# Splitting the last expert unit, its down projection and the last output store into two token halves across two PSUM banks

A Trainium2 kernel in raw Bass, reviewed for correctness before it was run.

## The reference

~~~python
import numpy as np
import jax
import jax.numpy as jnp
def _softmax(x, axis=-1):
    return jax.nn.softmax(x, axis=axis)
def _gelu(x):
    return jax.nn.gelu(x, approximate=True)
def _silu(x):
    return jax.nn.silu(x)
def _sigmoid(x):
    return jax.nn.sigmoid(x)
def _layernorm(x, axis=-1, eps=1e-05):
    m = jnp.mean(x, axis=axis, keepdims=True)
    v = jnp.var(x, axis=axis, keepdims=True)
    return (x - m) / jnp.sqrt(v + eps)
def _scatter_add(tgt, idx, src, axis=0):
    return tgt.at[idx].add(src)
def _segment_sum(src, seg, n):
    return jax.ops.segment_sum(src, seg, n)
kernel_name = 'mk_xattn_ffn_d1_seqx_r8_74af0e'
def setup_inputs(seed: int=0):
    np.random.seed(seed)
    _w = jnp.asarray
    def _rec_inputs():
        import jax
        import jax.numpy as jnp
        _rk = jax.random.key(seed)
        x = -0.000125 + 0.9999 * jax.random.normal(jax.random.fold_in(_rk, 1), (4, 512, 128), jnp.float32)
        _lenS = 512 - jax.random.randint(jax.random.fold_in(_rk, 7), (4,), 0, max(1, 512 // 4) + 1, jnp.int32)
        _lenS2 = 77 - jax.random.randint(jax.random.fold_in(_rk, 8), (4,), 0, max(1, 77 // 4) + 1, jnp.int32)
        _ctx_768P = jax.random.normal(jax.random.fold_in(_rk, 11), (4, 16, 96), jnp.float32)
        _ctx_768c = jax.random.dirichlet(jax.random.fold_in(_rk, 511), 0.3 * jnp.ones((16,), jnp.float32), (4, 77))
        _ctx_768t = jnp.einsum('bsk,bkd->bsd', _ctx_768c, _ctx_768P)
        _ctx_768t = _ctx_768t * jax.lax.rsqrt(jnp.mean(jnp.square(_ctx_768t)) + 1e-12) * 0.953939
        ctx_768 = 0.00272024 + 0.999456 * (_ctx_768t + 0.3 * jax.random.normal(jax.random.fold_in(_rk, 611), (4, 77, 96), jnp.float32))
        return (x, ctx_768)
    x, ctx_768 = _rec_inputs()
    def _L0_xattn_setup():
        import jax, jax.numpy as jnp
        import numpy as np
        N_HEADS = 16
        DIM_EMBED = 128
        DIM_CROSS = 96
        DIM_HEAD = DIM_EMBED // N_HEADS
        key = jax.random.key(seed)
        ks = jax.random.split(key, 10)
        B, Sq, Sk = (8, 512, 77)
        s_e = 1.0 / np.sqrt(DIM_EMBED)
        s_c = 1.0 / np.sqrt(DIM_CROSS)
        return {'x': jax.random.normal(ks[0], (B, Sq, DIM_EMBED), jnp.float32), 'y': jax.random.normal(ks[1], (B, Sk, DIM_CROSS), jnp.float32), 'wq': jax.random.normal(ks[2], (DIM_EMBED, DIM_EMBED), jnp.float32) * s_e, 'bq': jax.random.normal(ks[3], (DIM_EMBED,), jnp.float32) * 0.01, 'wk': jax.random.normal(ks[4], (DIM_CROSS, DIM_EMBED), jnp.float32) * s_c, 'bk': jax.random.normal(ks[5], (DIM_EMBED,), jnp.float32) * 0.01, 'wv': jax.random.normal(ks[6], (DIM_CROSS, DIM_EMBED), jnp.float32) * s_c, 'bv': jax.random.normal(ks[7], (DIM_EMBED,), jnp.float32) * 0.01, 'wo': jax.random.normal(ks[8], (DIM_EMBED, DIM_EMBED), jnp.float32) * s_e, 'bo': jax.random.normal(ks[9], (DIM_EMBED,), jnp.float32) * 0.01}
    _L0_xattn_all = _L0_xattn_setup()
    _L0_xattn_in = {k: v for k, v in _L0_xattn_all.items() if k in ('wq', 'bq', 'wk', 'bk', 'wv', 'bv', 'wo', 'bo')}
    del _L0_xattn_all
    def _L0_ffn_setup():
        import jax, jax.numpy as jnp
        import numpy as np
        DIM = 128
        EXPERT_DIM = 64
        N_EXPERTS = 16
        TOPK = 2
        SHARED_HIDDEN = EXPERT_DIM * TOPK
        B, T = (4, 128)
        def _moe_forward(x, router_w, router_bias, up_proj, gate_proj, down_proj, sh_gate, sh_up, sh_down):
            Bb, Tt, D = x.shape
            flat = x.reshape(Bb * Tt, D)
            N = flat.shape[0]
            logits = flat @ router_w.T
            topk_scores, topk_idx = jax.lax.top_k(logits + router_bias, TOPK)
            topk_scores = jax.nn.softmax(topk_scores, axis=-1)
            combine = jnp.zeros((N, N_EXPERTS), flat.dtype)
            combine = combine.at[jnp.arange(N)[:, None], topk_idx].add(topk_scores)
            up_all = jnp.einsum('nd,kde->nke', flat, up_proj)
            gate_all = jnp.einsum('nd,kde->nke', flat, gate_proj)
            hidden = jax.nn.silu(gate_all) * up_all
            down_all = jnp.einsum('nke,ked->nkd', hidden, down_proj)
            out = jnp.einsum('nk,nkd->nd', combine, down_all)
            sh_hidden = jax.nn.silu(flat @ sh_gate.T) * (flat @ sh_up.T)
            out = out + sh_hidden @ sh_down.T
            return out.reshape(Bb, Tt, D)
        key = jax.random.key(seed)
        ks = jax.random.split(key, 9)
        std = 0.02
        return {'x': jax.random.normal(ks[0], (B, T, DIM), jnp.float32), 'router_w': jax.random.normal(ks[1], (N_EXPERTS, DIM), jnp.float32) * std, 'router_bias': jnp.zeros((N_EXPERTS,), jnp.float32), 'up_proj': jax.random.normal(ks[2], (N_EXPERTS, DIM, EXPERT_DIM), jnp.float32) * std, 'gate_proj': jax.random.normal(ks[3], (N_EXPERTS, DIM, EXPERT_DIM), jnp.float32) * std, 'down_proj': jax.random.normal(ks[4], (N_EXPERTS, EXPERT_DIM, DIM), jnp.float32) * std, 'sh_gate': jax.random.normal(ks[5], (SHARED_HIDDEN, DIM), jnp.float32) * std, 'sh_up': jax.random.normal(ks[6], (SHARED_HIDDEN, DIM), jnp.float32) * std, 'sh_down': jax.random.normal(ks[7], (DIM, SHARED_HIDDEN), jnp.float32) * std}
    _L0_ffn_all = _L0_ffn_setup()
    _L0_ffn_in = {k: v for k, v in _L0_ffn_all.items() if k in ('router_w', 'router_bias', 'up_proj', 'gate_proj', 'down_proj', 'sh_gate', 'sh_up', 'sh_down')}
    del _L0_ffn_all
    return {'x': x, 'ctx_768': ctx_768, 'L0_xattn_wq': _L0_xattn_in['wq'], 'L0_xattn_bq': _L0_xattn_in['bq'], 'L0_xattn_wk': _L0_xattn_in['wk'], 'L0_xattn_bk': _L0_xattn_in['bk'], 'L0_xattn_wv': _L0_xattn_in['wv'], 'L0_xattn_bv': _L0_xattn_in['bv'], 'L0_xattn_wo': _L0_xattn_in['wo'], 'L0_xattn_bo': _L0_xattn_in['bo'], 'L0_ffn_router_w': _L0_ffn_in['router_w'], 'L0_ffn_router_bias': _L0_ffn_in['router_bias'], 'L0_ffn_up_proj': _L0_ffn_in['up_proj'], 'L0_ffn_gate_proj': _L0_ffn_in['gate_proj'], 'L0_ffn_down_proj': _L0_ffn_in['down_proj'], 'L0_ffn_sh_gate': _L0_ffn_in['sh_gate'], 'L0_ffn_sh_up': _L0_ffn_in['sh_up'], 'L0_ffn_sh_down': _L0_ffn_in['sh_down']}
def reference(x, ctx_768, L0_xattn_wq, L0_xattn_bq, L0_xattn_wk, L0_xattn_bk, L0_xattn_wv, L0_xattn_bv, L0_xattn_wo, L0_xattn_bo, L0_ffn_router_w, L0_ffn_router_bias, L0_ffn_up_proj, L0_ffn_gate_proj, L0_ffn_down_proj, L0_ffn_sh_gate, L0_ffn_sh_up, L0_ffn_sh_down):
    import jax
    import jax.numpy as jnp
    def _L0_xattn_ref(x, y, wq, bq, wk, bk, wv, bv, wo, bo):
        import jax, jax.numpy as jnp
        import numpy as np
        N_HEADS = 16
        DIM_EMBED = 128
        DIM_CROSS = 96
        DIM_HEAD = DIM_EMBED // N_HEADS
        B, Sq, E = x.shape
        H, D = (N_HEADS, DIM_HEAD)
        q = (x @ wq + bq).reshape(B, Sq, H, D).transpose(0, 2, 1, 3)
        k = (y @ wk + bk).reshape(B, -1, H, D).transpose(0, 2, 1, 3)
        v = (y @ wv + bv).reshape(B, -1, H, D).transpose(0, 2, 1, 3)
        scores = jnp.einsum('bhqd,bhkd->bhqk', q, k) / jnp.sqrt(jnp.asarray(D, x.dtype))
        attn = jax.nn.softmax(scores, axis=-1)
        out = jnp.einsum('bhqk,bhkd->bhqd', attn, v)
        out = out.transpose(0, 2, 1, 3).reshape(B, Sq, E)
        return out @ wo + bo
    def _L0_ffn_ref(x, router_w, router_bias, up_proj, gate_proj, down_proj, sh_gate, sh_up, sh_down):
        import jax, jax.numpy as jnp
        import numpy as np
        DIM = 128
        EXPERT_DIM = 64
        N_EXPERTS = 16
        TOPK = 2
        SHARED_HIDDEN = EXPERT_DIM * TOPK
        B, T = (4, 128)
        def _moe_forward(x, router_w, router_bias, up_proj, gate_proj, down_proj, sh_gate, sh_up, sh_down):
            Bb, Tt, D = x.shape
            flat = x.reshape(Bb * Tt, D)
            N = flat.shape[0]
            logits = flat @ router_w.T
            topk_scores, topk_idx = jax.lax.top_k(logits + router_bias, TOPK)
            topk_scores = jax.nn.softmax(topk_scores, axis=-1)
            combine = jnp.zeros((N, N_EXPERTS), flat.dtype)
            combine = combine.at[jnp.arange(N)[:, None], topk_idx].add(topk_scores)
            up_all = jnp.einsum('nd,kde->nke', flat, up_proj)
            gate_all = jnp.einsum('nd,kde->nke', flat, gate_proj)
            hidden = jax.nn.silu(gate_all) * up_all
            down_all = jnp.einsum('nke,ked->nkd', hidden, down_proj)
            out = jnp.einsum('nk,nkd->nd', combine, down_all)
            sh_hidden = jax.nn.silu(flat @ sh_gate.T) * (flat @ sh_up.T)
            out = out + sh_hidden @ sh_down.T
            return out.reshape(Bb, Tt, D)
        return _moe_forward(x, router_w, router_bias, up_proj, gate_proj, down_proj, sh_gate, sh_up, sh_down)
    x = x + _L0_xattn_ref(_layernorm(x, axis=-1), ctx_768, L0_xattn_wq, L0_xattn_bq, L0_xattn_wk, L0_xattn_bk, L0_xattn_wv, L0_xattn_bv, L0_xattn_wo, L0_xattn_bo)
    x = x + _L0_ffn_ref(_layernorm(x, axis=-1), L0_ffn_router_w, L0_ffn_router_bias, L0_ffn_up_proj, L0_ffn_gate_proj, L0_ffn_down_proj, L0_ffn_sh_gate, L0_ffn_sh_up, L0_ffn_sh_down)
    return x
_drawn_inputs = setup_inputs
def setup_inputs(seed=0):
    import zlib
    import numpy as np
    out = dict(_drawn_inputs(seed))
    spreads = {'L0_ffn_router_bias': (0.0, 0.8)}
    factors = {'L0_xattn_bq': 8.0,
     'L0_xattn_bk': 8.0,
     'L0_xattn_bv': 6.443,
     'L0_xattn_bo': 5.852,
     'L0_ffn_router_w': 8.0,
     'L0_ffn_up_proj': 8.0,
     'L0_ffn_gate_proj': 8.0,
     'L0_ffn_down_proj': 8.0,
     'L0_ffn_sh_gate': 8.0,
     'L0_ffn_sh_up': 8.0,
     'L0_ffn_sh_down': 8.0}
    for name, (base, spread) in spreads.items():
        noise = np.random.default_rng([zlib.crc32(name.encode()), seed]).standard_normal(out[name].shape)
        drawn = base * np.exp(spread * noise) if base else spread * noise
        out[name] = jnp.asarray(drawn.astype(out[name].dtype))
    for name, factor in factors.items():
        out[name] = (out[name] * factor).astype(out[name].dtype)
    return out
~~~

## The kernel before

This version passed the check below.

Parts that the change does not touch are left out, as marked.

~~~python
from contextlib import ExitStack
import concourse.bass as bass
from concourse import mybir
F32 = mybir.dt.float32
F32R = mybir.dt.float32r
U32 = mybir.dt.uint32
ALU = mybir.AluOpType
ACT = mybir.ActivationFunctionType
AX = mybir.AxisListType
P = 128
QUAD = 32
EPS = 1e-5
def build(nc, x, ctx_t, wq, bq, wk, wv, wo, bo, router_t, router_bias, up, gate, down,
          sh_gate_t, sh_up_t, sh_down_t, consts, v_mask_c, out):
    B, S, D = x.shape
    H, HD = 16, D // 16
    G, HG = 4, 4
    SK = ctx_t.shape[2]
    C1 = ctx_t.shape[0]
    GK = HG * SK
    KC = [(0, 104), (104, 206), (206, 308)]
    NJ = len(KC)
    T = S // P
    E, _, F = up.shape
    NP = E // 2
    NU = NP + 1
    SCALE = float(HD) ** -0.5
    assert D == P and GK == KC[-1][1] and 2 * F == P and HG * HD == QUAD
    ctx = ExitStack()
    with ctx:
        def sb(name, shape, dt=F32):
            return ctx.enter_context(nc.sbuf_tensor(name, shape, dt))
        def sem(name):
            return ctx.enter_context(nc.semaphore(name))
        x_sb = sb("x_sb", [P, B, T, D])
        x_bo = sb("x_bo", [P, B, T, D])
        x2 = sb("x2", [P, B, T, D])
        ctx_sb = sb("ctx_sb", [C1, B, SK])
        ctx_rep = sb("ctx_rep", [C1, B, HG, SK])
# ... lines 40 to 55 left out
        rb_sb = sb("rb_sb", [P, E])
        wg_sb = sb("wg_sb", [P, NU, P])
        wu_sb = sb("wu_sb", [P, NU, P])
        wg_hi = sb("wg_hi", [P, NU, P], F32R)
        wg_lo = sb("wg_lo", [P, NU, P], F32R)
        wu_hi = sb("wu_hi", [P, NU, P], F32R)
        wu_lo = sb("wu_lo", [P, NU, P], F32R)
        wd_sb = sb("wd_sb", [P, NU, D])
        sel = sb("sel", [P, E, F], F32R)
        k_st = sb("k_st", [P, G, B * SK], F32R)
# ... lines 66 to 83 left out
        att_t = sb("att_t", [P, S])
        x2t_hi = sb("x2t_hi", [P, B * S], F32R)
        x2t_lo = sb("x2t_lo", [P, B * S], F32R)
        logits = sb("logits", [P, T, E])
        top_v = sb("top_v", [P, T, 8])
        top_i = sb("top_i", [P, T, 8], U32)
        top_f = sb("top_f", [P, T, 2])
        gap = sb("gap", [P, T])
        gap_exp = sb("gap_exp", [P, T])
        gap_sum = sb("gap_sum", [P, T])
        top_w = sb("top_w", [P, T, 2])
        picked = sb("picked", [P, T, 2, E])
        combine = sb("combine", [P, T, E])
        comb_st = sb("comb_st", [P, T, P], F32R)
        comb_t = sb("comb_t", [P, B * S], F32R)
        silu = sb("silu", [P, 2, S])
        hid_u = sb("hid_u", [P, 2, S])
        hid = sb("hid", [P, 3, S])
        y_sb = sb("y_sb", [P, 2, T, D])
        banks = [ctx.enter_context(nc.psum_tensor(f"bank{i}", [P, 512], F32)) for i in range(8)]
        po, pd = banks[6], banks[7]
        acc = pd
        names = ("consts", "v_mask", "ctx", "wk", "wv", "wq", "bq", "wo", "bo", "rw", "rb", "wgu", "wd")
        ld = {n: sem(f"ld_{n}") for n in names}
        ld_x = [sem(f"ld_x{b}") for b in range(B)]
        bank_ready = [sem(f"bank{k}_ready") for k in range(6)]
        dve_step = sem("dve_step")
        var_ready = [sem("var1_ready"), sem("var2_ready")]
        rstd_ready = [sem("rstd1_ready"), sem("rstd2_ready")]
        picked_ready = sem("picked_ready")
        zeroed = sem("zeroed")
        ctx_rep_ready = sem("ctx_rep_ready")
        wq_split = sem("wq_split")
        rw_split = sem("rw_split")
        k_hi_ready = sem("k_hi_ready")
        k_st_ready = sem("k_st_ready")
        k_bd_ready = sem("k_bd_ready")
        v_bd_ready = sem("v_bd_ready")
        stats_ready = [sem("stats1_ready"), sem("stats2_ready")]
        xn_ready = [sem("xn1_ready"), sem("xn2_ready")]
        x_bo_ready = sem("x_bo_ready")
        xt_hi_ready = sem("xt_hi_ready")
        xt_lo_ready = sem("xt_lo_ready")
# ... lines 127 to 136 left out
        inv_t_ready = sem("inv_t_ready")
        att_ready = sem("att_ready")
        x2_ready = sem("x2_ready")
        x2t_hi_ready = sem("x2t_hi_ready")
# ... lines 141 to 149 left out
        silu_done = sem("silu_done")
        hid_u_done = sem("hid_u_done")
        hid_ready = sem("hid_ready")
        down_done = sem("down_done")
        y_ready = sem("y_ready")
        out_done = [sem("out_done_even"), sem("out_done_odd")]
        def projections(b):
            return [("norm", b, 0), ("xt", b, 0)] + [("q", b, g) for g in range(G)]
        def maxima(b):
            return [("sq", b, m) for m in range(T * G)]
        def place_maxima(b):
            return [("place_max", b, 0), ("max", b, 0)]
        def attention(b):
            steps = []
            for m in range(NJ * G):
                steps.append(("st", b, m))
                if m in (6, 10):
                    steps.append(("weigh", b, (m - 6) // G))
            return steps + [("weigh", b, NJ - 1), ("den_copy", b, 0)]
        def output(b):
            return [("den", b, 0), ("inv", b, 0), ("wo", b, 0), ("norm2", b, 0), ("x2t", b, 0), ("router", b, 0),
                    ("route", b, 0)]
        def combination(b):
            return [("gap_exp", b, 0), ("combine", b, 0), ("comb", b, 0)]
        def experts(n):
            steps = [("unit", n, 0)]
            for p in range(1, NU):
                steps += [("unit", n, p), ("down", n, p - 1)]
            return steps + [("down", n, NU - 1)]
        def weave(*tracks):
            placed = [(a + (z - a) * k / len(steps), n, step)
                      for n, (a, z, steps) in enumerate(tracks) for k, step in enumerate(steps)]
            return [step for _, _, step in sorted(placed, key=lambda x: x[:2])]
        PLAN = projections(0)[:1] + weave((0, 1, [("k", g, 0) for g in range(G)]), (.6, 1.3, projections(0)[1:2] + [("moments", 1, 0), ("k_bd", 0, 0)] + projections(0)[2:]))
        PLAN += weave((0, 1, maxima(0)), (0.0, 0.4, [("ctx_rep", b, 0) for b in range(B)]), (.3, .4, [("k_bd", 1, 0)]), (0, 1.2, projections(1)))
# ... lines 185 to 196 left out
        SINGLE = ("k", "v", "xt", "q", "max", "den", "inv", "wo", "x2t", "router", "comb", "sq", "st")
# ... lines 198 to 200 left out
        for kind, b, g in PLAN:
            for use in ([("gate", b, g), ("up", b, g), ("spread", b, g)][:3 if g > 0 else 2] if kind == "unit" else
                        [(kind, b, g)] if kind in SINGLE else []):
                k = len(uses) % 6
                before[use] = last_on[k]
                last_on[k] = use
                filled[k] += 1
                bank_of[use], count_of[use] = k, filled[k]
                uses.append(use)
        def bank(*use):
            return banks[bank_of[use]]
        def filled_by(*use):
            return bank_ready[bank_of[use]], count_of[use]
        def released(kind, b, g):
            if kind == "up":
                return (hid_u_done, b * NP + g) if g > 0 else (hid_ready, b * NU + 1)
            return {"k": (k_st_ready, b + 1), "v": (v_bd_ready, b + 1), "comb": (comb_t_ready, b + 1),
                    "den": (den_inv_ready, b + 1), "xt": (xt_lo_ready, b + 1), "q": (q_lo_ready, b * G + g + 1),
                    "inv": (inv_t_ready, b + 1), "wo": (x2_ready, b + 1), "x2t": (x2t_lo_ready, b + 1),
                    "max": (q_max_ready, (b + 1) * G), "router": (router_read, b + 1),
                    "sq": (max_done, b * T * G + g + 1), "st": (exp_done, b * NJ * G + g + 1),
                    "gate": (silu_done, b * NU + g + 1), "spread": (hid_ready, b * NU + g + 1)}[kind]
        weighed_before = {n: sum(1 for s in PLAN[:PLAN.index(("down", n, 0))] if s[0] == "den_copy")
                          for n in range(B)}
        stored_before = {b: sum(1 for s in PLAN[:PLAN.index(("weigh", b, 0))] if s[0] == "store")
                         for b in range(B)}
        def quads(g):
            return [a for a in range(4) if a != g]
        block = ctx.enter_context(nc.Block())
        @block.sync
        def _(sp):
            sp.dma_start(ctx_sb[:], ctx_t).then_inc(ld["ctx"], 16)
            sp.dma_start(wk_sb[:], wk).then_inc(ld["wk"], 16)
            sp.dma_start(cst[:], consts).then_inc(ld["consts"], 16)
            sp.dma_start(bq_sb[:], bq).then_inc(ld["bq"], 16)
            sp.dma_start(wv_sb[:], wv).then_inc(ld["wv"], 16)
            sp.dma_start(v_mask[:], v_mask_c).then_inc(ld["v_mask"], 16)
            for b in range(1, B):
                sp.dma_start(x_sb[:, b], x[b].rearrange("(t p) d -> p t d", p=P)).then_inc(ld_x[b], 16)
            sp.dma_start(bo_sb[:], bo.partition_broadcast(P)).then_inc(ld["bo"], 16)
            sp.dma_start(wo_sb[:], wo).then_inc(ld["wo"], 16)
            sp.dma_start(rw_sb[:], router_t).then_inc(ld["rw"], 16)
            sp.dma_start(rb_sb[:], router_bias.partition_broadcast(P)).then_inc(ld["rb"], 16)
            sp.dma_start(wg_sb[:, 1:NU, :].rearrange("p n (a f) -> p (n a) f", a=2),
                         gate.rearrange("e d f -> d e f")).then_inc(ld["wgu"], 16)
            sp.dma_start(wg_sb[:, 0, :], sh_gate_t).then_inc(ld["wgu"], 16)
            sp.dma_start(wu_sb[:, 1:NU, :].rearrange("p n (a f) -> p (n a) f", a=2),
                         up.rearrange("e d f -> d e f")).then_inc(ld["wgu"], 16)
            sp.dma_start(wu_sb[:, 0, :], sh_up_t).then_inc(ld["wgu"], 16)
            sp.dma_start(wd_sb[:, 1:NU, :], down.rearrange("(n a) f d -> (a f) n d", a=2)).then_inc(ld["wd"], 16)
            sp.dma_start(wd_sb[:, 0, :], sh_down_t).then_inc(ld["wd"], 16)
            for n in range(B):
                sp.wait_ge(y_ready, n + 1)
                sp.dma_start(out[n].rearrange("(t p) d -> p t d", p=P), y_sb[:, n % 2])\
                    .then_inc(out_done[n % 2], 16)
            sp.wait_ge(out_done[0], 16 * (B // 2))
            sp.wait_ge(out_done[1], 16 * (B // 2))
        @block.gpsimd
        def _(pool):
            def inverse_root(which, n):
                pool.wait_ge(stats_ready[which], n + 1)
                nc.gpsimd.tensor_scalar(var_eps[:, which], mean_var[:, which, :, 1], EPS, None, ALU.add)\
                    .then_inc(var_ready[which], 1)
                pool.wait_ge(var_ready[which], n + 1)
                nc.gpsimd.tensor_tensor(rstd[:, which], var_eps[:, which], minus_half[:], ALU.pow)\
                    .then_inc(rstd_ready[which], 1)
            def expand_k(b):
                for g in range(G):
                    if b == 0:
                        pool.wait_ge(k_st_ready, g + 1)
                    keys = k_st[:, g, b * SK:(b + 1) * SK].bitcast(F32)
                    nc.gpsimd.tensor_tensor(
                        k_bd[:, g, b].rearrange("p (h k) -> p h k", h=HG),
                        keys.unsqueeze(1).to_broadcast([P, HG, SK]),
                        k_mask[:, g].unsqueeze(2).to_broadcast([P, HG, SK]), ALU.mult).then_inc(k_bd_ready, 1)
            def add_bo(b):
                pool.wait_ge(ld_x[b], 16)
                nc.gpsimd.tensor_tensor(x_bo[:, b], x_sb[:, b], bo_sb[:].unsqueeze(1).to_broadcast([P, T, D]),
                                        ALU.add).then_inc(x_bo_ready, 1)
            nc.gpsimd.memset(minus_half[:], -0.5).then_inc(zeroed, 1)
            nc.gpsimd.memset(max_st[:].bitcast(F32), 0.0).then_inc(zeroed, 1)
# ... lines 282 to 309 left out
        def _(act):
            def copy_bank(dst, *use, done):
                act.wait_ge(*filled_by(*use))
                nc.scalar.activation(dst, bank(*use)[:, 0:dst.shape[-1]], ACT.Copy).then_inc(done, 1)
            act.dma_start(x_sb[:, 0], x[0].rearrange("(t p) d -> p t d", p=P)).then_inc(ld_x[0], 16)
            act.dma_start(wq_sb[:], wq).then_inc(ld["wq"], 16)
            for kind, b, g in PLAN:
# ... lines 317 to 320 left out
                elif kind == "q":
                    act.wait_ge(*filled_by("q", b, g))
                    if b == 0:
                        act.wait_ge(ld["bq"], 16)
                    nc.scalar.activation(q_st[:, b % 2, g], bank("q", b, g)[:, 0:S], ACT.Identity,
                                         bias=bq_sb[:, g:g + 1]).then_inc(q_hi_ready, 1)
                elif kind == "ctx_rep":
                    nc.scalar.activation(ctx_rep[:, b], ctx_sb[:, b].unsqueeze(1).to_broadcast([C1, HG, SK]),
                                         ACT.Copy).then_inc(ctx_rep_ready, 1)
                elif kind == "max":
                    act.wait_ge(*filled_by("max", b, 0))
                    for g in range(G):
                        a = slice(QUAD * g, QUAD * (g + 1))
                        nc.scalar.activation(q_st[a, b % 2, g], bank("max", b, 0)[a, 0:S], ACT.Copy)\
                            .then_inc(q_max_ready, 1)
                elif kind == "st":
                    e = b * NJ * G + g
                    rows = KC[g // G][1] - KC[g // G][0]
                    act.wait_ge(*filled_by("st", b, g))
                    if e >= 8:
                        act.wait_ge(pv_done, (e - 8) // G + 1)
                    nc.scalar.activation(probs[0:rows, e % 8], bank("st", b, g)[0:rows, :], ACT.Exp,
                                         scale=SCALE).then_inc(exp_done, 1)
                elif kind == "den_copy":
                    act.wait_ge(pv_done, NJ * (b + 1))
                    if b > 0:
                        act.wait_ge(*filled_by("den", b - 1, 0))
                    nc.scalar.activation(den_sb[:], pd[:], ACT.Copy).then_inc(den_copied, 1)
                elif kind == "inv":
                    copy_bank(inv_t[:], "inv", b, 0, done=inv_t_ready)
# ... lines 351 to 362 left out
                elif kind == "unit":
                    u = b * NU + g
                    act.wait_ge(*filled_by("gate", b, g))
                    if u >= 2:
                        act.wait_ge(*released("up", *divmod(u - 2, NU)))
                    nc.scalar.activation(silu[:, u % 2], bank("gate", b, g)[:], ACT.Silu).then_inc(silu_done, 1)
        @block.vector
        def _(dve):
            steps = [0]
            def chain(ins):
                ins.then_inc(dve_step, 1)
                steps[0] += 1
                dve.wait_ge(dve_step, steps[0])
            def moments(which, n, src):
                for t in range(T):
                    ins = nc.vector.bn_stats(stats[:, which, t], src[:, n, t])
                chain(ins)
                for t in range(T):
                    ins = nc.vector.bn_aggr(mean_var[:, which, t], stats[:, which, t])
                ins.then_inc(stats_ready[which], 1)
            def normalise(which, n, src):
                dve.wait_ge(rstd_ready[which], n + 1)
                if n > 0:
                    dve.wait_ge(*filled_by(("xt", "x2t")[which], n - 1, 0))
                for t in range(T):
                    ins = nc.vector.tensor_scalar(xn[:, which, t], src[:, n, t], mean_var[:, which, t, 0:1],
                                                  rstd[:, which, t:t + 1], ALU.subtract, ALU.mult)
                ins.then_inc(xn_ready[which], 1)
            def low_part(dst, hi, *use, hi_ready, done):
                dve.wait_ge(hi_ready, use[1] + 1)
                nc.vector.tensor_tensor(dst, bank(*use)[:, 0:S], hi.bitcast(F32), ALU.subtract).then_inc(done, 1)
            def expert(n, p):
                u = n * NU + p
                dve.wait_ge(silu_done, u + 1)
                dve.wait_ge(*filled_by("up", n, p))
                if u >= 3:
                    dve.wait_ge(down_done, u - 2)
                if p > 0:
                    nc.vector.tensor_tensor(hid_u[:, u % 2], bank("up", n, p)[:], silu[:, u % 2], ALU.mult)\
                        .then_inc(hid_u_done, 1)
                    dve.wait_ge(hid_u_done, n * NP + p)
                    dve.wait_ge(*filled_by("spread", n, p))
                    nc.vector.tensor_tensor(hid[:, u % 3], bank("spread", n, p)[:], hid_u[:, u % 2], ALU.mult)\
                        .then_inc(hid_ready, 1)
                else:
                    nc.vector.tensor_tensor(hid[:, u % 3], bank("up", n, p)[:], silu[:, u % 2], ALU.mult)\
                        .then_inc(hid_ready, 1)
            def route(b):
                dve.wait_ge(*filled_by("router", b, 0))
                if b == 0:
                    dve.wait_ge(ld["rb"], 16)
                parts = bank("router", b, 0)[:, 0:T * 2 * E].rearrange("p (t a e) -> p t a e", a=2, e=E)
                chain(nc.vector.tensor_tensor(logits[:], parts[:, :, 0], rb_sb[:].unsqueeze(1)
                                              .to_broadcast([P, T, E]), ALU.add))
                nc.vector.tensor_tensor(logits[:], parts[:, :, 1], logits[:], ALU.add).then_inc(router_read, 1)
                dve.wait_ge(router_read, b + 1)
                for t in range(T):
                    ins = nc.vector.max(top_v[:, t], logits[:, t])
                chain(ins)
                nc.vector.tensor_tensor(gap[:], top_v[:, :, 1], top_v[:, :, 0], ALU.subtract)\
                    .then_inc(gap_ready, 1)
                for t in range(T):
                    ins = nc.vector.max_index(top_i[:, t], top_v[:, t], logits[:, t])
                chain(ins)
                chain(nc.vector.tensor_copy(top_f[:], top_i[:, :, 0:2]))
                nc.vector.tensor_tensor(
                    picked[:], iota.unsqueeze(1).to_broadcast([P, 2 * T, E])
                    .rearrange("p (t a) e -> p t a e", a=2),
                    top_f[:].unsqueeze(3).to_broadcast([P, T, 2, E]), ALU.is_equal).then_inc(picked_ready, 1)
            def combine_weights(b):
                dve.wait_ge(gap_exp_ready, b + 1)
                chain(nc.vector.tensor_scalar(gap_sum[:], gap_exp[:], 1.0, None, ALU.add))
                chain(nc.vector.reciprocal(top_w[:, :, 0], gap_sum[:]))
                chain(nc.vector.tensor_tensor(top_w[:, :, 1], gap_exp[:], top_w[:, :, 0], ALU.mult))
                dve.wait_ge(picked_ready, b + 1)
                chain(nc.vector.tensor_tensor(picked[:], picked[:],
                                              top_w[:].unsqueeze(3).to_broadcast([P, T, 2, E]), ALU.mult))
                chain(nc.vector.tensor_tensor(combine[:], picked[:, :, 0], picked[:, :, 1], ALU.add))
                chain(nc.vector.tensor_copy(comb_st[:, :, 0:E], combine[:]))
                nc.vector.tensor_tensor(comb_st[:, :, QUAD:QUAD + E], combine[:],
                                        comb_st[:, :, 0:E].bitcast(F32), ALU.subtract).then_inc(comb_st_ready, 1)
            def row_maximum(b, m):
                t, g = m // G, m % G
                if b > 0 and m == 0:
                    dve.wait_ge(max_st_ready, b)
                dve.wait_ge(*filled_by("sq", b, m))
                nc.vector.tensor_reduce(neg_max[:, t, g * HG:(g + 1) * HG],
                                        bank("sq", b, m)[:, 0:GK].rearrange("p (h k) -> p h k", h=HG),
                                        AX.X, ALU.max, negate=True).then_inc(max_done, 1)
            def place_maximum(b):
                dve.wait_ge(max_done, (b + 1) * T * G)
                if b > 0:
                    dve.wait_ge(*filled_by("max", b - 1, 0))
                heads = neg_max[:].rearrange("p t (g h) -> p t g h", g=G)
                placed = max_st[:].rearrange("p t (g c) -> p t g c", g=G)
                chain(nc.vector.tensor_copy(placed[:, :, :, 0:HG], heads))
                nc.vector.tensor_tensor(placed[:, :, :, HG:2 * HG], heads, placed[:, :, :, 0:HG].bitcast(F32),
                                        ALU.subtract).then_inc(max_st_ready, 1)
            def store(n):
                dve.wait_ge(down_done, (n + 1) * NU)
                if n >= 2:
                    dve.wait_ge(out_done[n % 2], 16 * (n // 2))
                nc.vector.tensor_tensor(y_sb[:, n % 2].rearrange("p t d -> p (t d)"), acc[:],
                                        x2[:, n].rearrange("p t d -> p (t d)"), ALU.add).then_inc(y_ready, 1)
            dve.wait_ge(ld_x[0], 16)
            moments(0, 0, x_sb)
            dve.wait_ge(ld["wq"], 16)
            chain(nc.vector.tensor_copy(wq_hi[:], wq_sb[:]))
            nc.vector.tensor_tensor(wq_lo[:], wq_sb[:], wq_hi[:].bitcast(F32), ALU.subtract).then_inc(wq_split, 1)
            dve.wait_ge(zeroed, 3)
            for kind, b, g in PLAN:
                if kind == "k":
                    a = slice(QUAD * quads(b)[2], QUAD * quads(b)[2] + QUAD)
                    dve.wait_ge(k_hi_ready, b + 1)
                    nc.vector.tensor_tensor(k_st[a, b], bank("k", b, 0)[a, 0:B * SK], k_st[a, b].bitcast(F32),
                                            ALU.subtract).then_inc(k_st_ready, 1)
                elif kind == "v":
                    if b == 0:
                        dve.wait_ge(ld["v_mask"], 16)
                    dve.wait_ge(*filled_by("v", b, 0))
                    for j, (a, z) in enumerate(KC):
                        ins = nc.vector.tensor_tensor(v_bd[0:z - a, b, j], v_mask[0:z - a, j],
                                                      bank("v", b, 0)[0:z - a, j * D:(j + 1) * D], ALU.mult)
                    ins.then_inc(v_bd_ready, 1)
                elif kind == "moments":
                    dve.wait_ge(ld_x[b], 16)
# ... lines 489 to 493 left out
                elif kind == "q":
                    a = slice(QUAD * quads(g)[1], QUAD * quads(g)[1] + QUAD)
                    dve.wait_ge(q_hi_ready, b * G + g + 1)
                    nc.vector.scalar_tensor_tensor(
                        out=q_st[a, b % 2, g], in0=bank("q", b, g)[a, 0:S], scalar=bq_sb[a, g:g + 1],
                        in1=q_st[a, b % 2, g].bitcast(F32), op0=ALU.add, op1=ALU.subtract).then_inc(q_lo_ready, 1)
                elif kind == "sq":
                    row_maximum(b, g)
                elif kind == "place_max":
                    place_maximum(b)
                elif kind == "den":
                    dve.wait_ge(*filled_by("den", b, 0))
                    nc.vector.reciprocal(den_inv[:].rearrange("p t h -> p (t h)"),
                                         bank("den", b, 0)[:].rearrange("p (n d) -> p n d", d=HD)[:, :, 0])\
                        .then_inc(den_inv_ready, 1)
                    dve.wait_ge(den_inv_ready, b + 1)
# ... lines 510 to 512 left out
                elif kind == "inv":
                    dve.wait_ge(inv_t_ready, b + 1)
                    nc.vector.tensor_tensor(att_t[:], po[:], inv_t[:], ALU.mult).then_inc(att_ready, 1)
                elif kind == "wo":
                    dve.wait_ge(*filled_by("wo", b, 0))
                    dve.wait_ge(x_bo_ready, b + 1)
                    nc.vector.tensor_tensor(x2[:, b].rearrange("p t d -> p (t d)"), bank("wo", b, 0)[:],
                                            x_bo[:, b].rearrange("p t d -> p (t d)"), ALU.add)\
                        .then_inc(x2_ready, 1)
                    dve.wait_ge(x2_ready, b + 1)
                    moments(1, b, x2)
                elif kind == "norm2":
                    normalise(1, b, x2)
                elif kind == "x2t":
                    low_part(x2t_lo[:, b * S:(b + 1) * S], x2t_hi[:, b * S:(b + 1) * S], "x2t", b, 0,
# ... lines 528 to 539 left out
                elif kind == "store":
                    store(b)
        @block.tensor
        def _(pe):
            def take(*use):
                if before[use]:
                    pe.wait_ge(*released(*before[use]))
                return banks[bank_of[use]], bank_ready[bank_of[use]]
            def transposes(src, *use):
                ps, ready = take(*use)
                for t in range(T):
                    ins = nc.tensor.transpose(ps[:, t * P:(t + 1) * P], src(t), ident)
                ins.then_inc(ready, 1)
            def gate_up(n, p):
                tok = slice(n * S, (n + 1) * S)
                for kind, hi, lo in (("gate", wg_hi, wg_lo), ("up", wu_hi, wu_lo)):
                    ps, ready = take(kind, n, p)
                    nc.tensor.matmul(ps[:], hi[:, p], x2t_hi[:, tok], start=True, stop=False)
                    nc.tensor.matmul(ps[:], hi[:, p], x2t_lo[:, tok], start=False, stop=False)
                    nc.tensor.matmul(ps[:], lo[:, p], x2t_hi[:, tok], start=False, stop=True).then_inc(ready, 1)
                if p > 0:
                    ps, ready = take("spread", n, p)
                    if p == 1:
                        pe.wait_ge(comb_t_ready, n + 1)
                    nc.tensor.matmul(ps[:], sel[:, 2 * p - 2:2 * p].rearrange("p e f -> p (e f)"),
                                     comb_t[:, tok], start=True, stop=True).then_inc(ready, 1)
            def down_proj(n, p):
                u = n * NU + p
                if p == 0:
                    pe.wait_ge(den_copied, weighed_before[n])
                    if n > 0:
                        pe.wait_ge(y_ready, n)
                pe.wait_ge(hid_ready, u + 1)
                for t in range(T):
                    ins = nc.tensor.matmul(acc[:, t * D:(t + 1) * D], hid[:, u % 3, t * P:(t + 1) * P],
                                           wd_sb[:, p], start=(p == 0 and t == 0), stop=(p == NU - 1),
                                           skip_group_check=True)
                ins.then_inc(down_done, 1)
            pe.wait_ge(ld["ctx"], 16)
            pe.wait_ge(ld["wk"], 16)
            for kind, b, g in PLAN:
                if kind == "k":
                    ps, ready = take("k", b, 0)
                    nc.tensor.matmul(ps[:, 0:B * SK], wk_sb[:, b], ctx_sb[:].rearrange("c b k -> c (b k)"),
                                     start=True, stop=True).then_inc(ready, 1)
                elif kind == "xt":
                    if b == 0:
                        pe.wait_ge(ld["consts"], 16)
                    pe.wait_ge(xn_ready[0], b + 1)
                    transposes(lambda t: xn[:, 0, t], "xt", b, 0)
                elif kind == "v":
                    ps, ready = take("v", b, 0)
                    pe.wait_ge(ctx_rep_ready, b + 1)
                    if b == 0:
                        pe.wait_ge(ld["wv"], 16)
                    for j, (a, z) in enumerate(KC):
                        ins = nc.tensor.matmul(ps[0:z - a, j * D:(j + 1) * D],
                                               ctx_rep[:, b].rearrange("c h k -> c (h k)")[:, a:z], wv_sb[:],
                                               start=True, stop=True)
                    ins.then_inc(ready, 1)
                elif kind == "q":
                    ps, ready = take("q", b, g)
                    if b == 0 and g == 0:
                        pe.wait_ge(wq_split, 1)
                    pe.wait_ge(xt_hi_ready, b + 1)
                    nc.tensor.matmul(ps[:, 0:S], wq_hi[:, g], xt_hi[:], start=True, stop=False)
                    nc.tensor.matmul(ps[:, 0:S], wq_lo[:, g], xt_hi[:], start=False, stop=False)
                    pe.wait_ge(xt_lo_ready, b + 1)
                    nc.tensor.matmul(ps[:, 0:S], wq_hi[:, g], xt_lo[:], start=False, stop=True).then_inc(ready, 1)
                elif kind == "sq":
                    t, gr = g // G, g % G
                    ps, ready = take("sq", b, g)
                    if t == 0:
                        pe.wait_ge(q_lo_ready, b * G + gr + 1)
                        pe.wait_ge(k_bd_ready, b * G + gr + 1)
                    nc.tensor.matmul(ps[:, 0:GK], q_st[:, b % 2, gr, t * P:(t + 1) * P], k_bd[:, gr, b],
                                     start=True, stop=True).then_inc(ready, 1)
                elif kind == "max":
                    pe.wait_ge(max_st_ready, b + 1)
                    transposes(lambda t: max_st[:, t].bitcast(F32), "max", b, 0)
                elif kind == "st":
# ... lines 621 to 623 left out
                    if j == 0:
                        pe.wait_ge(q_max_ready, b * G + gr + 1)
                    nc.tensor.matmul(ps[0:z - a, :], k_bd[:, gr, b, a:z], q_st[:, b % 2, gr],
                                     start=True, stop=True).then_inc(ready, 1)
                elif kind == "weigh":
                    a, z = KC[g]
                    if g == 0:
                        pe.wait_ge(v_bd_ready, b + 1)
                        if b > 0:
                            pe.wait_ge(den_copied, b)
                            pe.wait_ge(att_ready, b)
                        if stored_before[b]:
                            pe.wait_ge(y_ready, stored_before[b])
                    for out_ps, lhs in ((po, v_bd[0:z - a, b, g]), (pd, v_mask[0:z - a, g])):
                        for gr in range(G):
                            e = b * NJ * G + g * G + gr
                            pe.wait_ge(exp_done, e + 1)
                            q = slice(QUAD * gr, QUAD * (gr + 1))
                            ins = nc.tensor.matmul(out_ps[q, :], lhs[:, q], probs[0:z - a, e % 8],
                                                   start=(g == 0), stop=(g == NJ - 1))
                    ins.then_inc(pv_done, 1)
                elif kind == "den":
                    pe.wait_ge(den_copied, b + 1)
# ... lines 647 to 650 left out
                elif kind == "wo":
                    ps, ready = take("wo", b, 0)
                    if b == 0:
                        pe.wait_ge(ld["wo"], 16)
                    pe.wait_ge(att_ready, b + 1)
                    for t in range(T):
                        ins = nc.tensor.matmul(ps[:, t * D:(t + 1) * D], att_t[:, t * P:(t + 1) * P], wo_sb[:],
                                               start=True, stop=True)
                    ins.then_inc(ready, 1)
                elif kind == "x2t":
                    pe.wait_ge(xn_ready[1], b + 1)
                    transposes(lambda t: xn[:, 1, t], "x2t", b, 0)
                elif kind == "router":
# ... lines 664 to 668 left out
                    for t in range(T):
                        tok = slice(b * S + t * P, b * S + (t + 1) * P)
                        nc.tensor.matmul(ps[:, t * 2 * E:t * 2 * E + E], x2t_lo[:, tok], rw_st[:, 0],
                                         start=True, stop=False, skip_group_check=True)
                        ins = nc.tensor.matmul(ps[:, t * 2 * E:(t + 1) * 2 * E], x2t_hi[:, tok],
                                               rw_st[:].rearrange("p a e -> p (a e)"), start=False, stop=True,
                                               skip_group_check=True)
                    ins.then_inc(ready, 1)
                elif kind == "comb":
                    pe.wait_ge(comb_st_ready, b + 1)
# ... lines 679 to 687 left out
_ARGS = ["x", "ctx_t", "wq", "bq", "wk", "wv", "wo", "bo", "router_t", "router_bias", "up", "gate", "down",
         "sh_gate_t", "sh_up_t", "sh_down_t", "consts", "v_mask"]
def kernel(**inputs):
# ... lines 691 to 695 left out
    B, SK, C = y.shape
    D = x.shape[2]
    E = a["up_proj"].shape[0]
    QUAD, G, HG, P = 32, 4, 4, 128
    HD = D // (G * HG)
# ... lines 701 to 732 left out
    iota = np.tile(np.arange(E, dtype=x.dtype), (P, 1))
# ... lines 734 to 742 left out
    for name in _ARGS:
        arr = np.ascontiguousarray(laid[name])
        arrays[f"in_{name}"] = arr
        aps.append(nc.dram_tensor(f"in_{name}", arr.shape, mybir.dt.from_np(arr.dtype), kind="ExternalInput").ap())
    aps.append(nc.dram_tensor("out_y", x.shape, F32, kind="ExternalOutput").ap())
# ... lines 748 to 751 left out
~~~

## The change

The tail of the kernel is a serial chain: the last expert product, its down projection, the residual add and the output DMA, each over all 512 tokens. The change cuts the final unit, number `B * NU - 1`, into two halves of 256 tokens, so that the second half's product and projection overlap the first half's projection, add and store. For the last batch the accumulator is divided between `pd` (token tiles 0 and 1) and `po` (tiles 2 and 3). The Vector engine can then read the finished half while the Tensor engine still writes the other. Every other unit and batch keeps its single full-width step.

~~~diff
--- before.py
+++ after.py
@@ -101,9 +101,8 @@
         hid = sb("hid", [P, 3, S])
         y_sb = sb("y_sb", [P, 2, T, D])
         banks = [ctx.enter_context(nc.psum_tensor(f"bank{i}", [P, 512], F32)) for i in range(8)]
         po, pd = banks[6], banks[7]
-        acc = pd
         names = ("consts", "v_mask", "ctx", "wk", "wv", "wq", "bq", "wo", "bo", "rw", "rb", "wgu", "wd")
         ld = {n: sem(f"ld_{n}") for n in names}
         ld_x = [sem(f"ld_x{b}") for b in range(B)]
         bank_ready = [sem(f"bank{k}_ready") for k in range(6)]
@@ -223,8 +222,12 @@
         weighed_before = {n: sum(1 for s in PLAN[:PLAN.index(("down", n, 0))] if s[0] == "den_copy")
                           for n in range(B)}
         stored_before = {b: sum(1 for s in PLAN[:PLAN.index(("weigh", b, 0))] if s[0] == "store")
                          for b in range(B)}
+        def shares(u):
+            return [slice(0, S // 2), slice(S // 2, S)] if u == B * NU - 1 else [slice(0, S)]
+        def acc_of(n, t):
+            return po if n == B - 1 and t >= T // 2 else pd
         def quads(g):
             return [a for a in range(4) if a != g]
         block = ctx.enter_context(nc.Block())
         @block.sync
@@ -249,13 +252,15 @@
             sp.dma_start(wu_sb[:, 0, :], sh_up_t).then_inc(ld["wgu"], 16)
             sp.dma_start(wd_sb[:, 1:NU, :], down.rearrange("(n a) f d -> (a f) n d", a=2)).then_inc(ld["wd"], 16)
             sp.dma_start(wd_sb[:, 0, :], sh_down_t).then_inc(ld["wd"], 16)
             for n in range(B):
-                sp.wait_ge(y_ready, n + 1)
-                sp.dma_start(out[n].rearrange("(t p) d -> p t d", p=P), y_sb[:, n % 2])\
-                    .then_inc(out_done[n % 2], 16)
+                for k, tok in enumerate(shares((n + 1) * NU - 1)):
+                    sp.wait_ge(y_ready, n + 1 + k)
+                    tiles = slice(tok.start // P, tok.stop // P)
+                    sp.dma_start(out[n].rearrange("(t p) d -> p t d", p=P)[:, tiles], y_sb[:, n % 2, tiles])\
+                        .then_inc(out_done[n % 2], 16)
             sp.wait_ge(out_done[0], 16 * (B // 2))
-            sp.wait_ge(out_done[1], 16 * (B // 2))
+            sp.wait_ge(out_done[1], 16 * (B // 2 + 1))
         @block.gpsimd
         def _(pool):
             def inverse_root(which, n):
                 pool.wait_ge(stats_ready[which], n + 1)
@@ -396,18 +401,19 @@
                 dve.wait_ge(silu_done, u + 1)
                 dve.wait_ge(*filled_by("up", n, p))
                 if u >= 3:
                     dve.wait_ge(down_done, u - 2)
-                if p > 0:
-                    nc.vector.tensor_tensor(hid_u[:, u % 2], bank("up", n, p)[:], silu[:, u % 2], ALU.mult)\
-                        .then_inc(hid_u_done, 1)
-                    dve.wait_ge(hid_u_done, n * NP + p)
-                    dve.wait_ge(*filled_by("spread", n, p))
-                    nc.vector.tensor_tensor(hid[:, u % 3], bank("spread", n, p)[:], hid_u[:, u % 2], ALU.mult)\
-                        .then_inc(hid_ready, 1)
-                else:
+                if p == 0:
                     nc.vector.tensor_tensor(hid[:, u % 3], bank("up", n, p)[:], silu[:, u % 2], ALU.mult)\
                         .then_inc(hid_ready, 1)
+                for k, tok in enumerate(shares(u) if p > 0 else []):
+                    nc.vector.tensor_tensor(hid_u[:, u % 2, tok], bank("up", n, p)[:, tok], silu[:, u % 2, tok],
+                                            ALU.mult).then_inc(hid_u_done, 1)
+                    dve.wait_ge(hid_u_done, n * NP + p + k)
+                    if k == 0:
+                        dve.wait_ge(*filled_by("spread", n, p))
+                    nc.vector.tensor_tensor(hid[:, u % 3, tok], bank("spread", n, p)[:, tok], hid_u[:, u % 2, tok],
+                                            ALU.mult).then_inc(hid_ready, 1)
             def route(b):
                 dve.wait_ge(*filled_by("router", b, 0))
                 if b == 0:
                     dve.wait_ge(ld["rb"], 16)
@@ -458,13 +464,16 @@
                 chain(nc.vector.tensor_copy(placed[:, :, :, 0:HG], heads))
                 nc.vector.tensor_tensor(placed[:, :, :, HG:2 * HG], heads, placed[:, :, :, 0:HG].bitcast(F32),
                                         ALU.subtract).then_inc(max_st_ready, 1)
             def store(n):
-                dve.wait_ge(down_done, (n + 1) * NU)
                 if n >= 2:
                     dve.wait_ge(out_done[n % 2], 16 * (n // 2))
-                nc.vector.tensor_tensor(y_sb[:, n % 2].rearrange("p t d -> p (t d)"), acc[:],
-                                        x2[:, n].rearrange("p t d -> p (t d)"), ALU.add).then_inc(y_ready, 1)
+                for k, tok in enumerate(shares((n + 1) * NU - 1)):
+                    dve.wait_ge(down_done, (n + 1) * NU + k)
+                    nc.vector.tensor_tensor(y_sb[:, n % 2].rearrange("p t d -> p (t d)")[:, tok],
+                                            acc_of(n, tok.start // P)[:, tok],
+                                            x2[:, n].rearrange("p t d -> p (t d)")[:, tok], ALU.add)\
+                        .then_inc(y_ready, 1)
             dve.wait_ge(ld_x[0], 16)
             moments(0, 0, x_sb)
             dve.wait_ge(ld["wq"], 16)
             chain(nc.vector.tensor_copy(wq_hi[:], wq_sb[:]))
@@ -568,14 +577,18 @@
                 if p == 0:
                     pe.wait_ge(den_copied, weighed_before[n])
                     if n > 0:
                         pe.wait_ge(y_ready, n)
-                pe.wait_ge(hid_ready, u + 1)
-                for t in range(T):
-                    ins = nc.tensor.matmul(acc[:, t * D:(t + 1) * D], hid[:, u % 3, t * P:(t + 1) * P],
-                                           wd_sb[:, p], start=(p == 0 and t == 0), stop=(p == NU - 1),
-                                           skip_group_check=True)
-                ins.then_inc(down_done, 1)
+                    if n == B - 1:
+                        pe.wait_ge(att_ready, B)
+                for k, tok in enumerate(shares(u)):
+                    pe.wait_ge(hid_ready, u + 1 + k)
+                    for t in range(tok.start // P, tok.stop // P):
+                        ins = nc.tensor.matmul(acc_of(n, t)[:, t * D:(t + 1) * D], hid[:, u % 3, t * P:(t + 1) * P],
+                                               wd_sb[:, p], start=(p == 0 and (t == 0 or acc_of(n, t) is not acc_of(n, t - 1))),
+                                               stop=(p == NU - 1),
+                                               skip_group_check=True)
+                    ins.then_inc(down_done, 1)
             pe.wait_ge(ld["ctx"], 16)
             pe.wait_ge(ld["wk"], 16)
             for kind, b, g in PLAN:
                 if kind == "k":
~~~

## The check

The check is the build for the chip, then a run in the instruction-level simulator with its race detector on. The run must end, and the outputs must be finite and agree with the reference within bounds. The ways it can end:

A. it passes
B. a data race: two accesses to the same memory (SBUF, PSUM or DRAM) that nothing orders, a PSUM bank conflict among them
C. a semaphore race: a wait that different increments can meet, or an increment or clear that is not ordered with a wait and can change what the wait sees
D. deadlock or hang: instructions wait on each other for ever, whether the build finds the cycle, the simulator stops, or the run times out
E. NaN or inf turns up in an output or on the way
F. wrong values: finite, but they differ from the reference by more than the check allows
G. a read of memory that was never written or still holds another tile's data, or an access out of bounds
H. the build refuses the kernel: no space, an operand or instruction that the hardware rules do not allow, or a check of the builder such as low-precision accumulation
I. the chip stops the program with an error

## The review, before the run

The constants are B=4, S=512, T=4, NU=9 and NP=8. The last unit is u=35, which is (3, 8). Only there does `shares` return two slices.

**PSUM bank `po` as accumulator (least trusted).** For n=3, `acc_of` sends t=0,1 to `pd` and t=2,3 to `po`.
- The earlier user of `po` is attention. PE writes it in `weigh`, and DVE reads it in `att_t[:], po[:], inv_t[:]`, which increments `att_ready` once per batch.
- `pe.wait_ge(att_ready, B)` waits for the fourth increment, so the last read is finished. No later `weigh` exists.
- `pd` is still guarded by `den_copied` and by `y_ready >= 3`.

**Start flags.** At p=0, t=0 starts in `pd`, t=1 does not, t=2 starts in `po` because the handles differ, and t=3 does not.
- The Trainium skill's PSUM page says a starting matmul clears the written-bits of the whole bank over the quadrants it writes. All 128 partitions are written here.
- So t=1 and t=3 overwrite at p=0, and every tile accumulates for p=1..8.
- The unused halves, `pd` columns 256:512 and `po` columns 0:256, are never read.

**Bank conflict in the tail.** `store(3)` with k=0 reads `pd[:, 0:256]` after `down_done >= 36`. That increment is on the t=1 matmul of unit 35, the last write to `pd`. PE then writes only `po`. The k=1 read takes `po[:, 256:512]` after 37. The columns match `t * D:(t + 1) * D`. The `up` and `spread` reads are in banks 0–5, which PE no longer writes by then.

**Counts.**
- `hid_u_done`: 31 before unit 35, then 32 and 33. The waits are `n * NP + p + k` = 32 and 33.
- `hid_ready`: 35 before, then 36 and 37. The waits are `u + 1 + k` = 36 and 37.
- `down_done`: 35 before, then 36 and 37. The waits are `(n + 1) * NU + k` = 36 and 37. The reuse wait `u - 2` is at most 33, inside the single-increment range.
- `y_ready`: 1, 2, 3, then 4 and 5. SP waits for `n + 1 + k`, which is 4 and 5 for the last batch. PE waits for at most 3.
- `out_done[0]`: 32 from n=0 and n=2. `out_done[1]`: 16 + 16 + 16 = 48, and the final wait is `16 * (B // 2 + 1)` = 48.

The extra increments come only at the end of each sequence. The `released` thresholds used by later bank users are therefore unshifted, since no bank use follows unit 35. The ACT wait on `up` reaches only u=33.

**Shared DMA semaphore.** Two DMAs for n=3 can be in flight on `out_done[1]`, but the only wait after them is for the full 48. The DVE wait for 16 in `store(3)` comes before the `y_ready` increments that release them, so only the n=1 DMA can meet it.

**SBUF reuse.**
- `hid[:, 2]` was last read by unit 32, covered by `down_done >= 33`.
- While PE reads the first half of `hid`, DVE writes the second, on disjoint columns.
- `y_sb[:, 1]` is protected by `out_done[1] >= 16`. The DMA of tiles 0:2 and the write of tiles 2:4 are disjoint.
- `hid_u` halves are read only after their own `hid_u_done` value.

**Deadlock.** DVE issues both halves of `hid` before `store(3)`, so PE can reach 37. Moving the `out_done` wait ahead of `down_done` is harmless, because it depends only on the store two batches earlier.

**Shapes and names.** `tiles` is 0:2, 2:4 or 0:4. The DRAM view `(t p) d -> p t d` is sliced on t, matching `y_sb`. Both visible uses of the removed `acc` are replaced. A hidden use is unlikely.

**Numerics.** The products, their order and the dtypes are unchanged per token.

Chances: A 93%, B 2%, C 1%, D 1%, E 0.5%, F 1%, G 0.5%, H 1%, I 0%.

Forecast: A

## The result

The version passed the check.

## An earlier try

An earlier version of this change failed with a data race:

~~~text
PsumBankConflict: PSUM bank conflict (core 0): PE WRITE(bank7) and the earlier DVE READ(bank7) both use PSUM bank 7, partitions 0-31, and nothing orders them: the earlier instruction is DVE instruction #382 and engine PE is only synchronized with DVE instructions through #381. Two engines may not access one 2048-byte PSUM bank within the same 32-partition quadrant at the same time, reads included and whether or not their bytes overlap (here partitions 0-127 on DVE and 0-127 on PE): the bank is one single-ported RAM per partition and the hardware does not arbitrate. On trn2 the NEFF runs to completion and NRT reports TRAINIUM_NC_ERROR_TYPE_PSUM_COLLISION (NRT_EXEC_COMPLETED_WITH_ERR, code 1004), a colliding read can return corrupted data and a colliding Activation or DVE write is mostly dropped; measured for every pairing of a PE write, an Activation read or write and a DVE read or write in one block, clean across quadrants and across banks. Order the two with a semaphore wait, or put them on different banks. (neuron-cc's scheduler fences such pairs, in a pass concourse does not run; Tile serializes the accesses to each PSUM bank.)
[cut]
~~~

From that version to this one:

~~~diff
--- before.py
+++ after.py
@@ -96,19 +96,18 @@
         combine = sb("combine", [P, T, E])
         comb_st = sb("comb_st", [P, T, P], F32R)
         comb_t = sb("comb_t", [P, B * S], F32R)
         silu = sb("silu", [P, 2, S])
         hid_u = sb("hid_u", [P, 2, S])
         hid = sb("hid", [P, 3, S])
         y_sb = sb("y_sb", [P, 2, T, D])
         banks = [ctx.enter_context(nc.psum_tensor(f"bank{i}", [P, 512], F32)) for i in range(8)]
         po, pd = banks[6], banks[7]
-        acc = pd
         names = ("consts", "v_mask", "ctx", "wk", "wv", "wq", "bq", "wo", "bo", "rw", "rb", "wgu", "wd")
         ld = {n: sem(f"ld_{n}") for n in names}
         ld_x = [sem(f"ld_x{b}") for b in range(B)]
         bank_ready = [sem(f"bank{k}_ready") for k in range(6)]
         dve_step = sem("dve_step")
         var_ready = [sem("var1_ready"), sem("var2_ready")]
         rstd_ready = [sem("rstd1_ready"), sem("rstd2_ready")]
         picked_ready = sem("picked_ready")
         zeroed = sem("zeroed")
@@ -220,18 +219,20 @@
                     "max": (q_max_ready, (b + 1) * G), "router": (router_read, b + 1),
                     "sq": (max_done, b * T * G + g + 1), "st": (exp_done, b * NJ * G + g + 1),
                     "gate": (silu_done, b * NU + g + 1), "spread": (hid_ready, b * NU + g + 1)}[kind]
         weighed_before = {n: sum(1 for s in PLAN[:PLAN.index(("down", n, 0))] if s[0] == "den_copy")
                           for n in range(B)}
         stored_before = {b: sum(1 for s in PLAN[:PLAN.index(("weigh", b, 0))] if s[0] == "store")
                          for b in range(B)}
         def shares(u):
             return [slice(0, S // 2), slice(S // 2, S)] if u == B * NU - 1 else [slice(0, S)]
+        def acc_of(n, t):
+            return po if n == B - 1 and t >= T // 2 else pd
         def quads(g):
             return [a for a in range(4) if a != g]
         block = ctx.enter_context(nc.Block())
         @block.sync
         def _(sp):
             sp.dma_start(ctx_sb[:], ctx_t).then_inc(ld["ctx"], 16)
             sp.dma_start(wk_sb[:], wk).then_inc(ld["wk"], 16)
             sp.dma_start(cst[:], consts).then_inc(ld["consts"], 16)
             sp.dma_start(bq_sb[:], bq).then_inc(ld["bq"], 16)
@@ -462,19 +463,20 @@
                 placed = max_st[:].rearrange("p t (g c) -> p t g c", g=G)
                 chain(nc.vector.tensor_copy(placed[:, :, :, 0:HG], heads))
                 nc.vector.tensor_tensor(placed[:, :, :, HG:2 * HG], heads, placed[:, :, :, 0:HG].bitcast(F32),
                                         ALU.subtract).then_inc(max_st_ready, 1)
             def store(n):
                 if n >= 2:
                     dve.wait_ge(out_done[n % 2], 16 * (n // 2))
                 for k, tok in enumerate(shares((n + 1) * NU - 1)):
                     dve.wait_ge(down_done, (n + 1) * NU + k)
-                    nc.vector.tensor_tensor(y_sb[:, n % 2].rearrange("p t d -> p (t d)")[:, tok], acc[:, tok],
+                    nc.vector.tensor_tensor(y_sb[:, n % 2].rearrange("p t d -> p (t d)")[:, tok],
+                                            acc_of(n, tok.start // P)[:, tok],
                                             x2[:, n].rearrange("p t d -> p (t d)")[:, tok], ALU.add)\
                         .then_inc(y_ready, 1)
             dve.wait_ge(ld_x[0], 16)
             moments(0, 0, x_sb)
             dve.wait_ge(ld["wq"], 16)
             chain(nc.vector.tensor_copy(wq_hi[:], wq_sb[:]))
             nc.vector.tensor_tensor(wq_lo[:], wq_sb[:], wq_hi[:].bitcast(F32), ALU.subtract).then_inc(wq_split, 1)
             dve.wait_ge(zeroed, 3)
             for kind, b, g in PLAN:
@@ -570,23 +572,26 @@
                         pe.wait_ge(comb_t_ready, n + 1)
                     nc.tensor.matmul(ps[:], sel[:, 2 * p - 2:2 * p].rearrange("p e f -> p (e f)"),
                                      comb_t[:, tok], start=True, stop=True).then_inc(ready, 1)
             def down_proj(n, p):
                 u = n * NU + p
                 if p == 0:
                     pe.wait_ge(den_copied, weighed_before[n])
                     if n > 0:
                         pe.wait_ge(y_ready, n)
+                    if n == B - 1:
+                        pe.wait_ge(att_ready, B)
                 for k, tok in enumerate(shares(u)):
                     pe.wait_ge(hid_ready, u + 1 + k)
                     for t in range(tok.start // P, tok.stop // P):
-                        ins = nc.tensor.matmul(acc[:, t * D:(t + 1) * D], hid[:, u % 3, t * P:(t + 1) * P],
-                                               wd_sb[:, p], start=(p == 0 and t == 0), stop=(p == NU - 1),
+                        ins = nc.tensor.matmul(acc_of(n, t)[:, t * D:(t + 1) * D], hid[:, u % 3, t * P:(t + 1) * P],
+                                               wd_sb[:, p], start=(p == 0 and (t == 0 or acc_of(n, t) is not acc_of(n, t - 1))),
+                                               stop=(p == NU - 1),
                                                skip_group_check=True)
                     ins.then_inc(down_done, 1)
             pe.wait_ge(ld["ctx"], 16)
             pe.wait_ge(ld["wk"], 16)
             for kind, b, g in PLAN:
                 if kind == "k":
                     ps, ready = take("k", b, 0)
                     nc.tensor.matmul(ps[:, 0:B * SK], wk_sb[:, b], ctx_sb[:].rearrange("c b k -> c (b k)"),
                                      start=True, stop=True).then_inc(ready, 1)
~~~

## Which parts matter

Each of these was run through the same check:

- the change without its part at lines 253 to 257 (from `sp.wait_ge(y_ready, n + 1)`) of the kernel before: failed with a data race ("RaceCondition: Single-core race (core 0) / WRITE(y_sb) without proper synchronization with prior op READ(y_sb) that updates out_done_odd to 32, but this WRITE only waited on out_done_odd >= 16. The prior op is SDMA packets on HWDGE queue of SP (qSPDynamicHW) engines 0,1,2,3,4,5,6,7,8,9,10,11,12,13,14,15 (#22 on engine 0). / Prior Instruction I-78 :  SP DMACopy wait:S[y_ready]>=4 out=[dt.float32@out_y_set+196608:[[128, 128], [16384, 4], [1, 128]]] in=[dt.float32@y_sb_set+512:[[1024, 128], [128, 4], [1, 128]]] queue=qSPDynamicHW mode=Copy oob_is_err=True c")
- the change without its part at lines 400 to 410 (from `if p > 0:`) of the kernel before: deadlocked ("DeadlockException: Deadlock detected! / simulate(): machine quiescent with 14 timeline(s) still parked — deadlock: /   core 0 I-1305: parked on SemWait { wait: SyncWait { sync_type: semaphore, id: 170, ant_name: Some("down_done"), wait_mode: sem_ge_imm, wait_value: Some(37), wait_reg: None }, receive_overhead_ns: 7 }")

## Why

Only unit 35, which is (3, 8), returns two slices from `shares`. Five places decide whether that split holds.

**The accumulator bank.** The first-half add, `acc_of(n, tok.start // P)[:, tok]` with k=0, waits for `down_done` 36. The second-half matmuls wait for `hid_ready` 37. DVE raises `hid_ready` to 37 in `expert`, before it enters `store`. Neither wait orders the k=0 add against the second-half matmuls, so the two may overlap.

The earlier try kept one accumulator, `acc = pd`, and the tool reported "PE WRITE(bank7) and the earlier DVE READ(bank7)". It added that PE was "only synchronized with DVE instructions through #381". That fits the `hid_ready` increment coming just before the add, although instruction numbers cannot be counted from the lines shown. The columns were disjoint, but the conflict is over the bank. This version adds no wait between the two. `return po if n == B - 1 and t >= T // 2 else pd` puts the second half in bank 6, so the overlap is harmless.

**Reuse of `po`.** Attention wrote this bank, and DVE last reads it in `nc.vector.tensor_tensor(att_t[:], po[:], inv_t[:], ALU.mult).then_inc(att_ready, 1)`. That runs once per batch, and `pe.wait_ge(att_ready, B)` waits for the fourth. PE already waits for the same count in its `wo` step for the last batch. By data flow that step must precede unit (3, 0), so the new wait may be redundant. Removing it was not run.

**Start flags.** At p=0, start is set at t=0 for `pd` and at t=2 for `po`. By the Trainium skill's page "PSUM — Partial Sum Buffer", a starting matmul clears the written-bits of its whole bank in the quadrants it writes, and a later one without start overwrites clear elements.
- With the old condition `t == 0` alone, t=2 and t=3 would add onto the attention result left in bank 6.
- With start on every t at p=0, t=1 would clear the bits of t=0, whose p=0 product would be overwritten at p=1.

Both slips would give finite wrong values; neither was run.

**Counts across engines.** `hid_ready`, `down_done` and `y_ready` each gain one increment at the very end: 37, 37 and 5.
- With the old `expert` body, `hid_ready` stops at 36. PE does the first half, raises `down_done` to 36, then waits for `hid_ready` 37, which no instruction supplies. DVE has already finished `expert`, passes the k=0 wait in `store` and parks at k=1. The run deadlocked there, on `down_done` with `wait_value: Some(37)`. This is a missing increment, not a cycle.
- With the old SP lines, `y_ready` 4 releases one DMA of all four tiles of `y_sb[:, 1]` after only the first half is written. The run reported a WRITE(y_sb) that "only waited on out_done_odd >= 16" against that DMA's read. The new loop sends `y_sb[:, n % 2, tiles]` after `n + 1 + k`, so each DMA reads only finished tiles.

**Output semaphore.** `out_done[1]` receives 16 three times, and the last wait is `16 * (B // 2 + 1)`, or 48. The two DMAs of the last batch share it, but nothing waits for a value between 16 and 48. The only wait for 16, in `store(3)`, comes before the `y_ready` increments that release them. Keeping 32 beside the split DMAs was not run.

The evidence does not show how much time the split saves. It also does not test the start flags or the `att_ready` wait one at a time.

## On a chip

The pass leaves open whether the overlap shortens the tail on a chip; nothing shown times it. The bank split does matter there, because the Trainium skill's page "PSUM — Partial Sum Buffer" says that the hardware does not arbitrate accesses by two engines to one bank and quadrant at the same time, and reports an error with possibly corrupted data.

## The review in hindsight

The review forecast a pass, and it was right. The deciding step was under "Bank conflict in the tail": after the increment on the t=1 matmul, "PE then writes only `po`", while the k=0 add reads `pd`. The earlier try, with both halves in `pd`, failed at that place.

Its counts, `hid_ready` 36 and 37 and `down_done` 36 and 37, are the ones that the run without the new `expert` part broke. Its note that the DMA of tiles 0:2 and the write of tiles 2:4 are disjoint is what the run without the SP part lost.

It named `po` as the least trusted place but did not note that PE's `wo` step already waits for the same `att_ready` count. It also did not say outright that no semaphore orders the k=0 add against the second-half matmuls, so that safety rests on the banks alone.

## What to carry to other kernels

When the end of a chain is split so that one engine drains the first half while the Tensor engine fills the second, check the PSUM bank before the columns: disjoint columns of one bank in the same quadrant can still conflict unless a wait orders the accesses. When one accumulator becomes two and start flags open the sums, as here, check that in each bank every quadrant written gets a starting matmul, the first of the sum's matmuls issued there, and that no later start in that bank and quadrant clears the bits of a sum still being built. Follow the extra increment through every engine in the chain: a producer left at one increment deadlocks its consumer, and a consumer left at the old count can read a half that is not yet written.
